# Rescheduling of the attention loop's P-transpose low parts, PSUM split low parts and output row adds across the Pool, Vector and Tensor engines

A Trainium2 kernel in raw Bass, reviewed for correctness before it was run.

## The reference

~~~python
import numpy as np
import jax
import jax.numpy as jnp
def _softmax(x, axis=-1):
    return jax.nn.softmax(x, axis=axis)
def _gelu(x):
    return jax.nn.gelu(x, approximate=True)
def _silu(x):
    return jax.nn.silu(x)
def _sigmoid(x):
    return jax.nn.sigmoid(x)
def _layernorm(x, axis=-1, eps=1e-05):
    m = jnp.mean(x, axis=axis, keepdims=True)
    v = jnp.var(x, axis=axis, keepdims=True)
    return (x - m) / jnp.sqrt(v + eps)
def _scatter_add(tgt, idx, src, axis=0):
    return tgt.at[idx].add(src)
def _segment_sum(src, seg, n):
    return jax.ops.segment_sum(src, seg, n)
kernel_name = 'mk_seq_postln_d1_jaxref_r8_f17f9a'
def setup_inputs(seed: int=0):
    np.random.seed(seed)
    _w = jnp.asarray
    def _L0_attn_setup():
        import jax, jax.numpy as jnp
        import numpy as np
        H, KV, HD, HID = (32, 8, 128, 512)
        THETA, FACTOR, HI_FF, LO_FF, ORIG_MAX = (500000.0, 8.0, 4.0, 1.0, 1024)
        def _llama3_inv_freq():
            inv = 1.0 / THETA ** (np.arange(0, HD, 2, dtype=np.float64) / HD)
            wavelen = 2.0 * np.pi / inv
            low_wl = ORIG_MAX / LO_FF
            high_wl = ORIG_MAX / HI_FF
            smooth = (ORIG_MAX / wavelen - LO_FF) / (HI_FF - LO_FF)
            scaled = np.where(wavelen > low_wl, inv / FACTOR, inv)
            mid = (wavelen <= low_wl) & (wavelen >= high_wl)
            scaled = np.where(mid, (1 - smooth) * inv / FACTOR + smooth * inv, scaled)
            return scaled.astype(np.float32)
        def _rope_cos_sin(T):
            inv = _llama3_inv_freq()
            pos = np.arange(T, dtype=np.float32)
            freqs = pos[:, None] * inv[None, :]
            emb = np.concatenate([freqs, freqs], axis=-1)
            return (jnp.asarray(np.cos(emb)), jnp.asarray(np.sin(emb)))
        def _rotate_half(x):
            x1, x2 = jnp.split(x, 2, axis=-1)
            return jnp.concatenate([-x2, x1], axis=-1)
        key = jax.random.key(seed)
        ks = jax.random.split(key, 5)
        s = 1.0 / np.sqrt(HID)
        return {'x': jax.random.normal(ks[0], (1, 256, HID), jnp.float32), 'wq': jax.random.normal(ks[1], (HID, H * HD), jnp.float32) * s, 'wk': jax.random.normal(ks[2], (HID, KV * HD), jnp.float32) * s, 'wv': jax.random.normal(ks[3], (HID, KV * HD), jnp.float32) * s, 'wo': jax.random.normal(ks[4], (H * HD, HID), jnp.float32) * s}
    _L0_attn_in = _L0_attn_setup()
    def _L0_ffn_setup():
        import jax, jax.numpy as jnp
        import numpy as np
        RMS_EPS = 1e-05
        key = jax.random.key(seed)
        k1, k2, k3, k4 = jax.random.split(key, 4)
        B, S, H, I = (1, 256, 512, 1792)
        x = jax.random.normal(k1, (B, S, H), dtype=jnp.float32)
        ln_w = jnp.ones((H,), dtype=jnp.float32)
        gate_w = jax.random.normal(k2, (I, H), dtype=jnp.float32) * 0.02
        up_w = jax.random.normal(k3, (I, H), dtype=jnp.float32) * 0.02
        down_w = jax.random.normal(k4, (H, I), dtype=jnp.float32) * 0.02
        return {'x': x, 'ln_w': ln_w, 'gate_w': gate_w, 'up_w': up_w, 'down_w': down_w}
    _L0_ffn_in = _L0_ffn_setup()
    _d = {'L0_attn_x': _L0_attn_in['x'], 'L0_attn_wq': _L0_attn_in['wq'], 'L0_attn_wk': _L0_attn_in['wk'], 'L0_attn_wv': _L0_attn_in['wv'], 'L0_attn_wo': _L0_attn_in['wo'], 'L0_ffn_ln_w': _L0_ffn_in['ln_w'], 'L0_ffn_gate_w': _L0_ffn_in['gate_w'], 'L0_ffn_up_w': _L0_ffn_in['up_w'], 'L0_ffn_down_w': _L0_ffn_in['down_w']}
    _x0 = _d['L0_attn_x']
    _d['L0_attn_x'] = jax.random.normal(jax.random.fold_in(jax.random.key(seed), 1), (1, 1024, 512), dtype=_x0.dtype)
    del _x0
    return _d
def reference(L0_attn_x, L0_attn_wq, L0_attn_wk, L0_attn_wv, L0_attn_wo, L0_ffn_ln_w, L0_ffn_gate_w, L0_ffn_up_w, L0_ffn_down_w):
    def _L0_attn_ref(x, wq, wk, wv, wo):
        import jax, jax.numpy as jnp
        import numpy as np
        H, KV, HD, HID = (32, 8, 128, 512)
        THETA, FACTOR, HI_FF, LO_FF, ORIG_MAX = (500000.0, 8.0, 4.0, 1.0, 1024)
        def _llama3_inv_freq():
            inv = 1.0 / THETA ** (np.arange(0, HD, 2, dtype=np.float64) / HD)
            wavelen = 2.0 * np.pi / inv
            low_wl = ORIG_MAX / LO_FF
            high_wl = ORIG_MAX / HI_FF
            smooth = (ORIG_MAX / wavelen - LO_FF) / (HI_FF - LO_FF)
            scaled = np.where(wavelen > low_wl, inv / FACTOR, inv)
            mid = (wavelen <= low_wl) & (wavelen >= high_wl)
            scaled = np.where(mid, (1 - smooth) * inv / FACTOR + smooth * inv, scaled)
            return scaled.astype(np.float32)
        def _rope_cos_sin(T):
            inv = _llama3_inv_freq()
            pos = np.arange(T, dtype=np.float32)
            freqs = pos[:, None] * inv[None, :]
            emb = np.concatenate([freqs, freqs], axis=-1)
            return (jnp.asarray(np.cos(emb)), jnp.asarray(np.sin(emb)))
        def _rotate_half(x):
            x1, x2 = jnp.split(x, 2, axis=-1)
            return jnp.concatenate([-x2, x1], axis=-1)
        B, T, _ = x.shape
        q = (x @ wq).reshape(B, T, H, HD).transpose(0, 2, 1, 3)
        k = (x @ wk).reshape(B, T, KV, HD).transpose(0, 2, 1, 3)
        v = (x @ wv).reshape(B, T, KV, HD).transpose(0, 2, 1, 3)
        cos, sin = _rope_cos_sin(T)
        q = q * cos + _rotate_half(q) * sin
        k = k * cos + _rotate_half(k) * sin
        rep = H // KV
        k = jnp.repeat(k, rep, axis=1)
        v = jnp.repeat(v, rep, axis=1)
        scores = jnp.einsum('bhtd,bhsd->bhts', q, k) * (1.0 / np.sqrt(HD))
        mask = jnp.tril(jnp.ones((T, T), dtype=bool))
        scores = jnp.where(mask, scores, -jnp.inf)
        att = jax.nn.softmax(scores, axis=-1)
        out = jnp.einsum('bhts,bhsd->bhtd', att, v)
        out = out.transpose(0, 2, 1, 3).reshape(B, T, H * HD)
        return out @ wo
    def _L0_ffn_ref(x, ln_w, gate_w, up_w, down_w):
        import jax, jax.numpy as jnp
        import numpy as np
        RMS_EPS = 1e-05
        var = jnp.mean(jnp.square(x), axis=-1, keepdims=True)
        nx = x * jax.lax.rsqrt(var + RMS_EPS) * ln_w
        g = jnp.einsum('bsh,ih->bsi', nx, gate_w)
        u = jnp.einsum('bsh,ih->bsi', nx, up_w)
        return jnp.einsum('bsi,hi->bsh', jax.nn.silu(g) * u, down_w)
    x = L0_attn_x
    x = _layernorm(x + _L0_attn_ref(x, L0_attn_wq, L0_attn_wk, L0_attn_wv, L0_attn_wo), axis=-1)
    x = _layernorm(x + _L0_ffn_ref(x, L0_ffn_ln_w, L0_ffn_gate_w, L0_ffn_up_w, L0_ffn_down_w), axis=-1)
    return x
_drawn_inputs = setup_inputs
def setup_inputs(seed=0):
    import zlib
    import numpy as np
    out = dict(_drawn_inputs(seed))
    spreads = {'L0_ffn_ln_w': (1.0, 0.2)}
    factors = {}
    for name, (base, spread) in spreads.items():
        noise = np.random.default_rng([zlib.crc32(name.encode()), seed]).standard_normal(out[name].shape)
        drawn = base * np.exp(spread * noise) if base else spread * noise
        out[name] = jnp.asarray(drawn.astype(out[name].dtype))
    for name, factor in factors.items():
        out[name] = (out[name] * factor).astype(out[name].dtype)
    return out
~~~

## The kernel before

This version passed the check below.

Parts that the change does not touch are left out, as marked.

~~~python
from contextlib import ExitStack
import concourse.bass as bass
from concourse import mybir
F32 = mybir.dt.float32
F32R = mybir.dt.float32r
BF16 = mybir.dt.bfloat16
ALU = mybir.AluOpType
ACT = mybir.ActivationFunctionType
AX = mybir.AxisListType
P = 128
HEADS, KV_HEADS, HD = 32, 8, 128
T, HID, INTER = 1024, 512, 1792
REP = HEADS // KV_HEADS
NT = T // P
NC = HID // P
HALF = T // 2
HT = NT // 2
GROUPS = KV_HEADS
PAIRS = INTER // (2 * P)
LN_EPS = 1e-5
RMS_EPS = 1e-5
SCALAR_TILES = NT - 1
EARLY_TILES = 2
WARM_UP = 9
MASKED = 3.0e38
QB = P // 4
PITCH = (4, 7)
UNITS = (16, 29)
SENT = ((0, 1), (2, 3), (4, 5), (6,), (7,))
ADDS_BEFORE = 2
KV_AT = {(2, 2): ("k", 0), (3, 2): ("k", 1), (3, 6): ("v", 0), (4, 2): ("v", 1)}
class Tally:
    PER = {
        "tile": REP * NT,
        "head": REP, "pt0": REP * 2, "pt1": REP * 3,
        "x": REP * 4 + 6,
        "copy": REP * 2 + 4,
# ... lines 38 to 51 left out
    def __getitem__(self, kind):
        return self.n[kind] + self.PER[kind] * self.group
    def at(self, kind, local):
        return local + self.PER[kind] * self.group
    def mark(self, name, kind):
        self.marks[name] = (kind, self.n[kind])
    def marked(self, name):
        return self.at(*self.marks[name])
    def add(self, kind, count=1):
        self.n[kind] += count
    def enter(self, group):
        self.group = group
    def leave(self, iterations):
        self.group = 0
        for kind, per in self.PER.items():
            self.n[kind] += per * (iterations - 1)
        for name, (kind, local) in self.marks.items():
            self.marks[name] = (kind, local + self.PER[kind] * (iterations - 1))
def products(kind, half):
    return {"pv": HT * (half + 1), "vt": HT}.get(kind, NC)
def extras(j, i, last=False):
    heads = REP if last else 2 * REP
    if i == 0 and j + 1 < heads:
        return [("q", 0, j + 1, 0, NC)]
    if i == 5 and j + 1 < heads:
        return [("q", 1, j + 1, 0, NC)]
    if (j, i) in KV_AT and not last:
        return [KV_AT[j, i] + (REP, 0, NC)]
    if i == 3 and j > 0:
        return [("pv", 1, j - 1, 0, HT)]
    if i == 4:
        return [("pv", 1, j - 1, HT, NT)] * (j > 0) + [("vt", h, j, 0, HT) for h in range(2)] * (j % REP == 0)
    if i == 7:
        return [("pv", 0, j, 0, HT)]
    return []
def row_tiles(j, i):
    return {1: [0, 1, 2], 2: [3], 6: [4, 5], 7: [6, 7]}.get(i, []) if j > 0 else []
def finished(j, i, last=False):
    return [(kind, half, head) for kind, half, head, _, end in extras(j, i, last) if end == products(kind, half)]
HIGH_AT = ((3, 0), (5, 0), (7, 0), (0, 1), (1, 1))
LOW_AT = {0: (2, 3), 1: (4,)}
ROPE_STEPS = {"sum": 2, "high": 3, "low": 4}
def ropes_due(stage, j, i, last=False):
    def projected(ago):
        jj, ii = divmod(j * NT + i - ago, NT)
        return [unit for unit in (finished(jj, ii, last) if jj >= 0 else []) if unit[0] in "qk"]
    before = sum(len(projected(later)) for later in range(1, ROPE_STEPS[stage]))
    return [unit + (before, before + len(projected(0))) for unit in projected(ROPE_STEPS[stage])]
FIRST_HEAD = [(0, i) for i in range(NT)]
LOOP_STEPS = [(j, i) for j in range(1, REP + 1) for i in range(NT)]
LAST_STEPS = [(j, i) for j in range(1, REP) for i in range(NT)]
X_PARTS = [(0, 0, 1), (0, 1, 2), (0, 2, NC), (1, 0, 2), (1, 2, NC)]
START = [("q", 0), ("k", 0), ("q", 1), ("k", 1), ("v", 0), ("v", 1)]
def score_chunks(i):
    width = P * (i + 1)
    if width <= 512:
        return [(0, 0, width)]
    return [(0, 0, width // 2), (512, width // 2, width // 2)]
def layer_kernel(nc, x, x_t, wq, wk, wv, wo, ln_w, gate_t, up_t, down_t, cos_t, sin_t, out):
    x_v = x.rearrange("b (i p) d -> p (b i) d", p=P)
    out_v = out.rearrange("b (i p) d -> p (b i) d", p=P)
    wq_v = wq.rearrange("(c p) n -> p c n", p=P)
    wk_v = wk.rearrange("(c p) n -> p c n", p=P)
    wv_v = wv.rearrange("(c p) n -> p c n", p=P)
    ln_w_v = ln_w.rearrange("(c p) -> p c", p=P)
    x_t_v = x_t.rearrange("(c p) t -> p c t", p=P)
    gate_v = gate_t.rearrange("(c p) i -> p c i", p=P)
    up_v = up_t.rearrange("(c p) i -> p c i", p=P)
    down_v = down_t.rearrange("(n p) k -> p n k", p=P)
    with ExitStack() as ctx:
        def sb(name, shape, dt=F32):
            return ctx.enter_context(nc.sbuf_tensor(name, [P] + shape, dt))
        def sem(name):
            return ctx.enter_context(nc.semaphore(name))
        y = sb("y", [NT, HID])
        xT_hi, xT_lo = sb("xT_hi", [NC, T], F32R), sb("xT_lo", [NC, T], F32R)
        PT_hi = [sb(f"PT_hi{h}", [4, UNITS[h] * QB], F32R) for h in range(2)]
# ... lines 129 to 152 left out
        def flat(tensor):
            dims = "abc"[:len(tensor.shape) - 1]
            return tensor[:] if len(dims) == 1 else tensor[:].rearrange(f"p {' '.join(dims)} -> p ({' '.join(dims)})")
        def part(tensor, at, shape):
            size = shape[0] * shape[1]
# ... lines 158 to 167 left out
        S = ctx.enter_context(nc.psum_tensor("S", [P, 2, T], F32))
        ACC = ctx.enter_context(nc.psum_tensor("ACC", [P, 4, HALF], F32))
        xbank = [[S[:, c // 2, (c % 2) * HALF:(c % 2 + 1) * HALF] for c in range(NC)],
                 [ACC[:, c] for c in range(NC)]]
        def of_tiles(tensor, tiles, key=None):
            half, first, count = tiles[0] // HT, tiles[0] % HT, len(tiles)
            units = tensor[half][:].rearrange("p a (n i) -> p a n i", i=QB)
            if key is not None:
                at = first * PITCH[half] + key
                return units[:, :, at:at + (count - 1) * PITCH[half] + 1:PITCH[half], :]
# ... lines 178 to 235 left out
        def _(sp):
# ... lines 237 to 261 left out
            def turn_over(k):
                half, tiles = SENT[k][0] // HT, SENT[k]
                cols = slice(tiles[0] % HT * PITCH[half] * QB, (tiles[-1] % HT * PITCH[half] + tiles[-1] + 1) * QB)
                for a in range(4):
                    src = turned[half][a * QB:(a + 1) * QB, :, cols]
                    sp.dma_start(PT_lo[half][:, a, cols].bitcast(F32), src).then_inc(pt_in[k], 16)
            def step(j, i, last=False):
                n.add("tile")
                for k, tiles in enumerate(SENT):
# ... lines 271 to 295 left out
            with sp.Fori(0, GROUPS - 1) as g:
                n.enter(g)
                for j, i in LOOP_STEPS:
                    if i == 1 and j in (1, 3):
                        sp.wait_ge(wo_done, g * REP + j)
                        w_v = wk_v if j == 1 else wv_v
                        sp.dma_start(wkvo_raw[:], w_v[:, :, bass.ds(g * HD + HD, HD)]).then_inc(wkv_in, 16)
                    if i == 0:
                        load_wq(g * REP + (j + 2))
                    if i == 5:
                        load_wo(g * REP + j, *((wkv_done, g * 2 + (3 + j // 2)) if j % 2 else (wo_done, g * REP + j)))
                    step(j, i)
            n.leave(GROUPS - 1)
            for j, i in LAST_STEPS:
                if i == 0 and j + 2 < REP:
                    load_wq((GROUPS - 1) * REP + j + 2)
                if i == 5:
                    load_wo((GROUPS - 1) * REP + j, wo_done, (GROUPS - 1) * REP + j)
                step(j, i, last=True)
                if (j, i) == (REP - 1, 5):
                    sp.wait_ge(pt_in[0], HEADS * 64)
# ... lines 317 to 336 left out
            for t in range(NT):
                sp.wait_ge(*((out_ready, t + 1) if t < SCALAR_TILES else (last_ready, t + 1 - SCALAR_TILES)))
                sp.dma_start(out_v[:, t, :], y[:, t, :]).then_inc(out_done, 16)
            sp.wait_ge(out_done, 16 * NT)
        @block.gpsimd
        def _(pool):
# ... lines 343 to 351 left out
            for half, begin, end in ((0, 1, 4), (0, 11, 12), (1, 5, 7)):
                nc.gpsimd.memset(turned[half][:, :, begin * QB:end * QB], 0.0).then_inc(const_done, 1)
            def split(kind, raw, hi, lo, arrived, done, both=False):
                if both:
                    pool.wait_ge(arrived, n[kind] * 16 + 16)
                    nc.gpsimd.tensor_tensor(hi, raw, zero[:, 0:1].to_broadcast([P, NC * HD]), ALU.add).then_inc(w_hi_done, 1)
                pool.wait_ge(w_hi_done, n["wq"] + n["wo"] + n["wkv"] + 1)
                nc.gpsimd.tensor_tensor(lo, raw, hi.bitcast(F32), ALU.subtract).then_inc(done, 1)
                n.add(kind)
            def split_wq(both=False):
                split("wq", flat(wq_raw), flat(wq_hi), flat(wq_lo), wq_in, wq_done, both)
            def split_wkv(first=False, both=False):
                hi, lo = (wo_hi[:, 1], wo_lo[:, 1]) if first else (flat(wkv_hi), flat(wkv_lo))
                split("wkv", flat(wkvo_raw), hi, lo, wkv_in, wkv_done, both)
            def split_wo():
                slot = n.n["wo"] % 2
                split("wo", flat(wkvo_raw), wo_hi[:, slot], wo_lo[:, slot], wo_in, wo_done)
            def rope_sum(half, ago):
                r, cols = (n.n["rope"] - 1 - ago) % 2, slice(half * HALF, (half + 1) * HALF)
                n.add(f"rot{r}")
                pool.wait_ge(rot_in[r], n[f"rot{r}"] * 32)
                nc.gpsimd.tensor_tensor(qk_raw[:, r], qk_raw[:, r], cos_sb[:, cols], ALU.mult).then_inc(product_done, 1)
                nc.gpsimd.tensor_tensor(rope_s[:, r], rope_s[:, r], sin_sb[:, cols], ALU.mult).then_inc(product_done, 1)
                n.add("product", 2)
                pool.wait_ge(product_done, n["product"])
                nc.gpsimd.tensor_tensor(qk_raw[:, r], qk_raw[:, r], rope_s[:, r], ALU.add).then_inc(rope_sum_done, 1)
            def rope_low(hi, lo, ago=0):
                r = (n.n["rope"] - 1 - ago) % 2
                pool.wait_ge(rope_hi_done, n["rope"] - ago)
                nc.gpsimd.tensor_tensor(lo, qk_raw[:, r], hi.bitcast(F32), ALU.subtract).then_inc(rope_lo_done, 1)
            def k_half(a, slot, half):
                return a[:, bass.ds(slot, 1), half * HALF:(half + 1) * HALF].rearrange("p a b -> p (a b)")
            def qk_halves(kind, half, head, k_slot):
                if kind == "q":
                    return [a[:, half * HALF:(half + 1) * HALF] for a in (Q_hi, Q_lo)]
                return [k_half(a, k_slot, half) for a in (K_hi, K_lo)]
            def pt_low(k):
                pool.wait_ge(pt_hi_done[0], n["pt0"] + 1)
                lo, hi = of_tiles(PT_lo, SENT[k]), of_tiles(PT_hi, SENT[k])
                nc.gpsimd.tensor_tensor(lo, lo.bitcast(F32), hi.bitcast(F32), ALU.subtract).then_inc(pt_lo_done[0], 1)
                n.add("pt0")
            def step(j, i, k_slot, last=False):
                if i == 4 and not last and j in (1, 3):
                    split_wkv()
                for _, half, _, later, _ in ropes_due("sum", j, i, last):
                    rope_sum(half, later)
                for kind, half, head, later, _ in ropes_due("low", j, i, last):
                    rope_low(*qk_halves(kind, half, head, k_slot), later)
                if i == 4:
                    pt_low(0)
                if i == 7:
                    split_wo()
                if i == 6:
                    if not (last and j >= REP - 2):
                        split_wq()
                    pt_low(1)
                for kind, half, head in finished(j, i, last):
                    n.add("rope", kind in "qk")
                    n.add("copy", kind in "qkv")
            pool.wait_ge(wq_done, 1)
            n.add("wq")
            split_wkv(both=True)
            split_wkv(first=True, both=True)
            pool.wait_ge(x_done, 3)
            split_wq(both=True)
            pool.wait_ge(cos_in, 16)
            pool.wait_ge(sin_in, 16)
            pool.wait_ge(rope_lo_done, 4)
            n.add("copy", len(START))
            n.add("rope", 4)
            n.add("rot0", 2)
            n.add("rot1", 2)
            for j, i in FIRST_HEAD:
                step(j, i, 0)
            with pool.Fori(0, GROUPS - 1) as g:
                n.enter(g)
                k_slot = pool.snap((g + 1) % 2)
                for j, i in LOOP_STEPS:
                    step(j, i, k_slot)
            n.leave(GROUPS - 1)
            for j, i in LAST_STEPS:
                step(j, i, 0, last=True)
            def act_low(u, unit_no):
                pool.wait_ge(act_hi_done, unit_no)
                half, i2 = divmod(u, 2)
                cols = slice(half * HALF, (half + 1) * HALF)
                nc.gpsimd.tensor_tensor(act[1][:, i2, cols], rope_s[:, u % 2], act[0][:, i2, cols].bitcast(F32),
                                        ALU.subtract).then_inc(act_lo_done, 1)
            def weight_low(number, raw, w):
                pool.wait_ge(fw_hi_done, number + 1)
                nc.gpsimd.tensor_tensor(w[1], raw, w[0].bitcast(F32), ALU.subtract).then_inc(fw_lo_done, 1)
            def pair(p, last=False):
                for u in range(4):
                    act_low(u, p * 4 + (u + 1))
                    if u == 0:
                        weight_low(p * 3 + 2, down_raw, dT)
                if not last:
                    weight_low(p * 3 + 3, gate_raw, gT)
                    weight_low(p * 3 + 4, up_raw, uT)
            weight_low(0, gate_raw, gT)
            weight_low(1, up_raw, uT)
            with pool.Fori(0, PAIRS - 1) as p:
                pair(p)
            pair(PAIRS - 1, last=True)
        @block.scalar
        def _(act_e):
            n = Tally()
            def exponent(j, i):
# ... lines 460 to 470 left out
                n.add("tile")
            def pt_high(k, head):
                act_e.wait_ge(pt_in[k], head * 64 + 64)
                nc.scalar.activation(of_tiles(PT_hi, SENT[k]), of_tiles(PT_lo, SENT[k]).bitcast(F32),
                                     ACT.Copy).then_inc(pt_hi_done[SENT[k][0] // HT], 1)
# ... lines 476 to 479 left out
            def rope_high(hi, ago=0, summed=qk_raw):
                act_e.wait_ge(rope_sum_done, n["rope"] - ago)
                nc.scalar.activation(hi, summed[:, (n.n["rope"] - 1 - ago) % 2], ACT.Copy).then_inc(rope_hi_done, 1)
            def copy_out(kind, half, start=False):
                act_e.wait_ge(x_done, n["x"] + 1)
                dst, src = qk_raw[:, n.n["rope"] % 2], ACC[:, n.n["x"] % 2 * 2]
                if kind == "v":
                    dst = V_stage[:, half * HALF:(half + 1) * HALF].rearrange("p (k i b) -> p k b i", k=HT, b=4)
                    src = src.rearrange("p (k b i) -> p k b i", k=HT, b=4)
                if kind in "qk" and n.n["rope"] >= 2:
                    act_e.wait_ge(rope_sum_done if start else rope_lo_done, n["rope"] - 1)
                nc.scalar.activation(dst, src, ACT.Copy,
                                     scale=-1.0 if kind == "q" else 1.0).then_inc(copy_done, 1)
                n.add("rope", kind in "qk")
                n.add("x")
            def split_high(kind, half):
                act_e.wait_ge(x_done, n["x"] + 1)
                bank = n.n["x"] % 2 * 2
                if kind == "pv":
                    dst, src = by_query(O_hi, half), by_block(bank)
                else:
                    dst, src = V_hi[:, half * HT:(half + 1) * HT, :].rearrange("p a b -> p (a b)"), ACC[:, bank]
                nc.scalar.activation(dst, src, ACT.Copy).then_inc(split_hi_done, 1)
                n.add("x")
            def step(j, i, k_slot, last=False):
                if not (last and (j, i) == LAST_STEPS[-1]):
                    exponent(j + (i + 1) // NT, (i + 1) % NT)
                for kind, half, head in finished(j, i, last):
                    if kind in "qkv":
                        copy_out(kind, half)
                    else:
                        split_high(kind, half)
                for k, (step_of, ago) in enumerate(HIGH_AT):
                    if i == step_of and j >= ago:
                        pt_high(k, n["head"] - ago)
                if i == 3 and not last and j in (1, 3):
# ... lines 516 to 521 left out
                for kind, half, head, _, later in ropes_due("high", j, i, last):
# ... lines 523 to 525 left out
                    rope_high(hi, later)
            def xT_high(half, count, banks, scale=False):
                for c in range(NC):
                    act_e.wait_ge(xt_done, count + c + 1)
                    nc.scalar.activation(xT_hi[:, c, half * HALF:(half + 1) * HALF], banks[c], ACT.Copy,
                                         scale=ln_w_sb[:, c:c + 1] if scale else 1.0).then_inc(xt_hi_done, 1)
            act_e.wait_ge(wq_in, 16)
            nc.scalar.activation(wq_hi[:], wq_raw[:], ACT.Copy).then_inc(w_hi_done, 1)
# ... lines 534 to 583 left out
            def act_high(p, u):
# ... lines 585 to 587 left out
                nc.scalar.activation(act[0][:, i2, cols], rope_s[:, u % 2], ACT.Copy).then_inc(act_hi_done, 1)
            def pair(p, first=False, last=False):
                for u in range(4):
                    silu(p, u)
# ... lines 592 to 594 left out
                    if u == 0:
                        if not first:
                            act_e.wait_ge(y_done, p * NT + y_base)
                        weight_high(p, 2)
                if not last:
                    weight_high(p + 1, 0)
                    weight_high(p + 1, 1)
# ... lines 602 to 606 left out
            layer_deviation(0)
            split_high("pv", 1)
            rms_deviation(0)
            weight_high(0, 0)
            weight_high(0, 1)
            act_e.wait_ge(ln_w_in, 16)
            xT_high(0, 0, xbank[0], scale=True)
            layer_deviation(1)
            rms_deviation(1)
            pair(0, first=True)
            with act_e.Fori(1, PAIRS - 1) as p:
                pair(p)
            pair(PAIRS - 1, last=True)
            def normalise(t):
                act_e.wait_ge(shift_done, t + 1)
# ... lines 622 to 629 left out
        def _(dve):
# ... lines 631 to 645 left out
            def turn(i, tile):
# ... lines 647 to 650 left out
                nc.vector.transpose(dst.rearrange("p b (r i) -> p r b i", i=QB),
                                    src.rearrange("p (r b i) -> p r b i", b=4, i=QB)).then_inc(turn_done, 1)
            def pt_low(k):
                dve.wait_ge(pt_hi_done[1], n["pt1"] + 1)
                lo, hi = of_tiles(PT_lo, SENT[k]), of_tiles(PT_hi, SENT[k])
                nc.vector.tensor_tensor(lo, lo.bitcast(F32), hi.bitcast(F32), ALU.subtract).then_inc(pt_lo_done[1], 1)
                n.add("pt1")
            def start_low(k):
                dve.wait_ge(rope_hi_done, k + 1)
                kind, half = START[k]
                cols = slice(half * HALF, (half + 1) * HALF)
                hi, lo = [a[:, cols] for a in (Q_hi, Q_lo)] if kind == "q" else [a[:, 0, cols] for a in (K_hi, K_lo)]
                nc.vector.tensor_tensor(lo, start_c[:, k % 2], hi.bitcast(F32), ALU.subtract).then_inc(rope_lo_done, 1)
            def start_rope(k, meanwhile=None):
                half, r = START[k][1], k % 2
                cols = slice(half * HALF, (half + 1) * HALF)
                dve.wait_ge(copy_done, k + 1)
                if k >= 2:
                    dve.wait_ge(rope_lo_done, k - 1)
                nc.vector.tensor_tensor(start_c[:, r], qk_raw[:, r], cos_sb[:, cols], ALU.mult).then_inc(start_product_done, 1)
                if k >= 1:
                    start_low(k - 1)
                if meanwhile:
                    meanwhile()
                dve.wait_ge(rot_in[r], (k // 2 + 1) * 32)
                nc.vector.tensor_tensor(rope_s[:, r], rope_s[:, r], sin_sb[:, cols], ALU.mult).then_inc(start_product_done, 1)
                dve.wait_ge(start_product_done, 2 * k + 2)
                nc.vector.tensor_tensor(start_c[:, r], start_c[:, r], rope_s[:, r], ALU.add).then_inc(rope_sum_done, 1)
            def split_low(kind, half, head):
                dve.wait_ge(split_hi_done, n["split"] + 1)
                bank = n.n["x"] % 2 * 2
                if kind == "pv":
                    (hi, lo), src = [by_query(a, half) for a in (O_hi, O_lo)], by_block(bank)
                else:
                    hi, lo = [a[:, half * HT:(half + 1) * HT, :].rearrange("p a b -> p (a b)") for a in (V_hi, V_lo)]
                    src = ACC[:, bank]
                nc.vector.tensor_tensor(lo, src, hi.bitcast(F32), ALU.subtract).then_inc(split_done, 1)
                n.add("x")
                n.add("split")
                if kind == "pv":
                    reciprocals(head, half)
            def reciprocals(head, half):
                rows = slice(half * HT, (half + 1) * HT)
                nc.vector.reciprocal(row_rcp[:, head % 2, rows], row_sum[:, head % 2, rows]).then_inc(rcp_done, 1)
                n.add("recip")
            def add_rows(t, head):
                dve.wait_ge(y_done, n["y"] + 1)
                dve.wait_ge(rcp_done, n["recip"])
                nc.vector.scalar_tensor_tensor(out=y[:, t, :], in0=ACC[:, 1 + n.n["y"] % 2 * 2],
                                               scalar=row_rcp[:, head % 2, t:t + 1], in1=y[:, t, :],
                                               op0=ALU.mult, op1=ALU.add).then_inc(y_free, 1)
                n.add("y")
            def step(j, i, last=False):
                tile = n.n["tile"] - 1
                if not (last and (j, i) == LAST_STEPS[-1]):
                    maximum((i + 1) % NT)
                turn(i, tile)
                for k in LOW_AT.get(i, ()) if j > 0 else ():
                    pt_low(k)
                for kind, half, head in finished(j, i, last):
                    if kind in ("pv", "vt"):
                        split_low(kind, half, head)
                    else:
                        n.add("x")
                for t in row_tiles(j, i):
                    add_rows(t, j - 1)
            nc.vector.memset(eps_ln[:], LN_EPS).then_inc(eps_done, 1)
            dve.wait_ge(w_hi_done, 1)
            nc.vector.tensor_tensor(wq_lo[:], wq_raw[:], wq_hi[:].bitcast(F32), ALU.subtract).then_inc(wq_done, 1)
            for half in range(2):
                for c in range(NC):
                    dve.wait_ge(xt_hi_done, half * NC + c + 1)
                    cols = slice(half * HALF, (half + 1) * HALF)
                    nc.vector.tensor_tensor(xT_lo[:, c, cols], xT_raw[:, c, cols], xT_hi[:, c, cols].bitcast(F32),
                                            ALU.subtract).then_inc(xt_lo_done, 1)
            dve.wait_ge(const_done, 8)
            dve.wait_ge(cos_in, 16)
            dve.wait_ge(sin_in, 16)
            for k in range(3):
                start_rope(k)
            start_rope(3, meanwhile=lambda: maximum(0))
            start_low(3)
            dve.wait_ge(copy_done, len(START))
            nc.vector.memset(eps_rms[:], RMS_EPS).then_inc(y_free, ADDS_BEFORE)
            n.add("x", len(START))
            for j, i in FIRST_HEAD:
                step(j, i)
            dve.wait_ge(x_in, 16)
            with dve.Fori(0, GROUPS - 1) as g:
                n.enter(g)
                for j, i in LOOP_STEPS:
                    step(j, i)
            n.leave(GROUPS - 1)
            for j, i in LAST_STEPS:
                step(j, i, last=True)
            def product(p, u, first=False):
                dve.wait_ge(silu_done, p * 4 + (u + 1))
                if u >= 2 or not first:
                    dve.wait_ge(act_lo_done, p * 4 + (u - 1))
                nc.vector.tensor_tensor(rope_s[:, u % 2], S[:, u % 2, HALF:2 * HALF], qk_raw[:, u % 2],
# ... lines 751 to 753 left out
                nc.vector.tensor_tensor(y[:, t, :], ACC[:, t % HT], y[:, t, :], ALU.add).then_inc(y_free, 1)
            def pair(p):
                for u in range(4):
                    product(p, u)
                for t in range(NT):
                    down_add(p, t)
            def statistics(t, rows_done):
                dve.wait_ge(y_free, rows_done + ADDS_BEFORE)
                nc.vector.bn_stats(stats[:, t, :], y[:, t, :]).then_inc(stats_done, 1)
            def aggregate(t):
                n.add("stats")
                dve.wait_ge(stats_done, n["stats"])
                nc.vector.bn_aggr(mean_var[:, t, :], stats[:, t, :]).then_inc(var_done, 1)
            def variances(ts, rows_done):
                for t in ts:
                    statistics(t, rows_done)
                for t in ts:
                    aggregate(t)
            def inverses(turn, cols):
                dve.wait_ge(std_done, turn)
                nc.vector.reciprocal(inv_spread[:, cols], spread[:, cols]).then_inc(inv_done, 1)
                dve.wait_ge(inv_done, turn)
            def layer_norm(t):
                return nc.vector.tensor_scalar(y[:, t, :], y[:, t, :], mean_var[:, t, 0:1], inv_spread[:, t:t + 1],
                                               ALU.subtract, ALU.mult)
            def rms_norm(t):
                nc.vector.tensor_scalar(nx[t], y[:, t, :], inv_spread[:, t:t + 1], None, ALU.mult).then_inc(nx_done, 1)
            def xT_low(half):
                for c in range(NC):
                    dve.wait_ge(xt_hi_done, (2 + half) * NC + c + 1)
                    cols = slice(half * HALF, (half + 1) * HALF)
                    nc.vector.scalar_tensor_tensor(out=xT_lo[:, c, cols], in0=xbank[half][c], scalar=ln_w_sb[:, c:c + 1],
                                                   in1=xT_hi[:, c, cols].bitcast(F32), op0=ALU.mult,
                                                   op1=ALU.subtract).then_inc(xt_lo_done, 1)
            tiles = [range(HT), range(HT, NT)]
            cols = [slice(0, HT), slice(HT, NT)]
            dve.wait_ge(ln_w_in, 16)
            for t in tiles[0]:
                add_rows(t, REP - 1)
            variances(tiles[0], n["y"])
            for k in (2, 3, 4):
                pt_low(k)
            inverses(1, cols[0])
            for t in tiles[0]:
                if t == 2:
                    split_low("pv", 1, REP - 1)
                layer_norm(t).then_inc(ln_done, 1)
            for t in (4, 5):
                add_rows(t, REP - 1)
            inverses(2, cols[0])
            for t in tiles[0]:
                rms_norm(t)
            for t in (6, 7):
                add_rows(t, REP - 1)
            y_base = n["y"]
            xT_low(0)
            variances(tiles[1], y_base)
            inverses(3, cols[1])
            for t in tiles[1]:
                layer_norm(t).then_inc(ln_done, 1)
            inverses(4, cols[1])
            for t in tiles[1]:
                rms_norm(t)
            product(0, 0, first=True)
            xT_low(1)
            for u in range(1, 4):
                product(0, u, first=True)
            for t in range(NT):
                down_add(0, t)
            with dve.Fori(1, PAIRS - 1) as p:
                pair(p)
            def inverse(t):
                dve.wait_ge(std_done, 5 + t)
                nc.vector.reciprocal(inv_spread[:, t:t + 1], spread[:, t:t + 1]).then_inc(inv_done, 1)
            def finish(t):
                dve.wait_ge(inv_done, 5 + t)
                if t < SCALAR_TILES:
                    nc.vector.scalar_tensor_tensor(out=shift[:, t:t + 1], in0=mean_var[:, t, 0:1], scalar=-1.0,
                                                   in1=inv_spread[:, t:t + 1], op0=ALU.mult, op1=ALU.mult).then_inc(shift_done, 1)
                else:
                    layer_norm(t).then_inc(last_ready, 1)
            for u in range(3):
                product(PAIRS - 1, u)
            early = range(EARLY_TILES)
            for t in range(NT):
# ... lines 839 to 841 left out
                if t > EARLY_TILES:
                    for done in early if t == EARLY_TILES + 1 else [t - 2]:
                        finish(done)
                if t > 0:
                    aggregate(t - 1)
                statistics(t, y_base + (PAIRS - 1) * NT + t + 1)
                if t >= EARLY_TILES:
                    for done in early if t == EARLY_TILES else [t - 1]:
                        inverse(done)
            aggregate(NT - 1)
# ... lines 852 to 855 left out
        def _(pe):
            n = Tally()
            def product(dst, a, b, start, stop):
                nc.tensor.matmul(dst, a[0], b[0], start=start, stop=False)
                nc.tensor.matmul(dst, a[0], b[1], start=False, stop=False)
                return nc.tensor.matmul(dst, a[1], b[0], start=False, stop=stop)
            def scores(j, i, k_slot):
                slot = n.n["tile"] % 2
# ... lines 864 to 868 left out
                for col, key, width in score_chunks(i):
                    dst = S[:, slot, col:col + width]
                    k = [a[:, bass.ds(k_slot, 1), key:key + width].rearrange("p a b -> p (a b)") for a in (K_hi, K_lo)]
                    nc.tensor.matmul(dst, q[0], k[0], start=True, stop=False)
                    nc.tensor.matmul(dst, q[0], k[1], start=False, stop=False)
                    last = nc.tensor.matmul(dst, q[1], k[0], start=False, stop=True)
                last.then_inc(score_done, 1)
                n.add("tile")
            def other(kind, half, head, begin, end, start=False):
                bank = n.n["x"] % 2 * 2
                acc, count = ACC[:, bank], products(kind, half)
                if begin == 0 and ("bank", bank) in n.marks:
                    pe.wait_ge(copy_done if n.marks["bank", bank][0] == "copy" else split_done, n.marked(("bank", bank)))
                if begin == 0 and kind in "qkv":
                    if kind == "q":
                        pe.wait_ge(wq_done, n["wq"] + 1)
                    else:
                        pe.wait_ge(wkv_done, n["wkv"] + 1)
                for k in range(begin, end):
                    if start and kind == "q":
                        pe.wait_ge(xt_lo_done, half * NC + k + 1)
                    if kind in "qkv":
                        w = (wq_hi, wq_lo) if kind == "q" else (wkv_hi, wkv_lo)
                        if start and kind == "v":
                            w = [a[:, 1].rearrange("p (c n) -> p c n", n=HD) for a in (wo_hi, wo_lo)]
                        cols = slice(half * HALF, (half + 1) * HALF)
# ... lines 895 to 899 left out
                    if kind == "pv":
                        first = max(0, k - HT * half)
                        if k == 0:
                            pe.wait_ge(pt_lo_done[half], (n[f"pv{half}"] + 1) * (2 + half))
                        pts = [of_tiles(pt, range(half * HT + first, half * HT + HT), k) for pt in (PT_hi, PT_lo)]
                        last = product(acc.rearrange("p (a u i) -> p a u i", a=4, i=QB)[:, :, first:, :],
# ... lines 906 to 921 left out
            def rows(t):
                if t % HT == 0:
                    pe.wait_ge(split_done, n.marked(("pv", t // HT)))
                pe.wait_ge(wo_done, n["wo"] + 1)
                pe.wait_ge(y_free, n["y"] + (ADDS_BEFORE - 1))
                cols, slot = slice(t * P, (t + 1) * P), n.n["wo"] % 2
                o, w = (O_hi[:, cols], O_lo[:, cols]), (wo_hi[:, slot], wo_lo[:, slot])
                product(ACC[:, 1 + n.n["y"] % 2 * 2], o, w, True, True).then_inc(y_done, 1)
                n.add("y")
                n.add("wo", t == NT - 1)
            def step(j, i, slots, last=False):
                if not (last and (j, i) == LAST_STEPS[-1]):
                    following = j + (i + 1) // NT
# ... lines 935 to 948 left out
            for _ in range(WARM_UP):
                nc.tensor.matmul(ACC[:, 1, 0:P], ident[:], ident[:], start=True, stop=True).then_inc(warm_done, 1)
            pe.wait_ge(warm_done, WARM_UP)
            for u, (kind, half) in enumerate(START):
# ... lines 953 to 964 left out
            for j, i in LAST_STEPS:
                step(j, i, ((GROUPS - 1) % 2, 0), last=True)
            def gate_up(p, u, first=False):
                half, i2 = divmod(u, 2)
                if u >= 2 or not first:
# ... lines 970 to 1035 left out
_INS = ['L0_attn_x', 'L0_attn_wq', 'L0_attn_wk', 'L0_attn_wv', 'L0_attn_wo',
        'L0_ffn_ln_w', 'L0_ffn_gate_w', 'L0_ffn_up_w', 'L0_ffn_down_w']
def kernel(**inputs):
# ... lines 1039 to 1052 left out
    for name, a in arrays.items():
        args.append(nc.dram_tensor(name, a.shape, mybir.dt.from_np(a.dtype), kind="ExternalInput").ap())
    args.append(nc.dram_tensor("out_0_dram", (1, T, HID), F32, kind="ExternalOutput").ap())
# ... lines 1056 to 1059 left out
~~~

## The change

The change spreads the Vector engine's work more evenly over the steps of a head. The second-half `pt_low` calls move to one per step, the output rows are added two per step, and the low part of each PV or V-transpose split is taken one step after its product, so that the Vector engine does not stall on the Scalar engine's high part. The Pool engine takes its two `pt_low` calls first in steps 4 and 5, ahead of rope and weight splits, so the PV products have their inputs sooner.

~~~diff
--- before.py
+++ after.py
@@ -84,13 +84,13 @@
     if i == 7:
         return [("pv", 0, j, 0, HT)]
     return []
 def row_tiles(j, i):
-    return {1: [0, 1, 2], 2: [3], 6: [4, 5], 7: [6, 7]}.get(i, []) if j > 0 else []
+    return {1: [0, 1], 2: [2, 3], 6: [4, 5], 7: [6, 7]}.get(i, []) if j > 0 else []
 def finished(j, i, last=False):
     return [(kind, half, head) for kind, half, head, _, end in extras(j, i, last) if end == products(kind, half)]
 HIGH_AT = ((3, 0), (5, 0), (7, 0), (0, 1), (1, 1))
-LOW_AT = {0: (2, 3), 1: (4,)}
+LOW_AT = {0: (2,), 1: (3,), 2: (4,)}
 ROPE_STEPS = {"sum": 2, "high": 3, "low": 4}
 def ropes_due(stage, j, i, last=False):
     def projected(ago):
         jj, ii = divmod(j * NT + i - ago, NT)
@@ -390,22 +390,20 @@
                 lo, hi = of_tiles(PT_lo, SENT[k]), of_tiles(PT_hi, SENT[k])
                 nc.gpsimd.tensor_tensor(lo, lo.bitcast(F32), hi.bitcast(F32), ALU.subtract).then_inc(pt_lo_done[0], 1)
                 n.add("pt0")
             def step(j, i, k_slot, last=False):
+                if i in (4, 5):
+                    pt_low(i - 4)
                 if i == 4 and not last and j in (1, 3):
                     split_wkv()
                 for _, half, _, later, _ in ropes_due("sum", j, i, last):
                     rope_sum(half, later)
                 for kind, half, head, later, _ in ropes_due("low", j, i, last):
                     rope_low(*qk_halves(kind, half, head, k_slot), later)
-                if i == 4:
-                    pt_low(0)
+                if i == 6 and not (last and j >= REP - 2):
+                    split_wq()
                 if i == 7:
                     split_wo()
-                if i == 6:
-                    if not (last and j >= REP - 2):
-                        split_wq()
-                    pt_low(1)
                 for kind, half, head in finished(j, i, last):
                     n.add("rope", kind in "qk")
                     n.add("copy", kind in "qkv")
             pool.wait_ge(wq_done, 1)
@@ -699,20 +697,22 @@
                 nc.vector.scalar_tensor_tensor(out=y[:, t, :], in0=ACC[:, 1 + n.n["y"] % 2 * 2],
                                                scalar=row_rcp[:, head % 2, t:t + 1], in1=y[:, t, :],
                                                op0=ALU.mult, op1=ALU.add).then_inc(y_free, 1)
                 n.add("y")
+            def splits(j, i, last=False):
+                for kind, half, head in finished(j, i, last) if j >= 0 else ():
+                    if kind in ("pv", "vt"):
+                        split_low(kind, half, head)
+                    else:
+                        n.add("x")
             def step(j, i, last=False):
                 tile = n.n["tile"] - 1
                 if not (last and (j, i) == LAST_STEPS[-1]):
                     maximum((i + 1) % NT)
                 turn(i, tile)
                 for k in LOW_AT.get(i, ()) if j > 0 else ():
                     pt_low(k)
-                for kind, half, head in finished(j, i, last):
-                    if kind in ("pv", "vt"):
-                        split_low(kind, half, head)
-                    else:
-                        n.add("x")
+                splits(*((j, i - 1) if i else (j - 1, NT - 1)), last)
                 for t in row_tiles(j, i):
                     add_rows(t, j - 1)
             nc.vector.memset(eps_ln[:], LN_EPS).then_inc(eps_done, 1)
             dve.wait_ge(w_hi_done, 1)
@@ -786,8 +786,9 @@
                                                    in1=xT_hi[:, c, cols].bitcast(F32), op0=ALU.mult,
                                                    op1=ALU.subtract).then_inc(xt_lo_done, 1)
             tiles = [range(HT), range(HT, NT)]
             cols = [slice(0, HT), slice(HT, NT)]
+            splits(*LAST_STEPS[-1], last=True)
             dve.wait_ge(ln_w_in, 16)
             for t in tiles[0]:
                 add_rows(t, REP - 1)
             variances(tiles[0], n["y"])
~~~

## The check

The check is the build for the chip, then a run in the instruction-level simulator with its race detector on. The run must end, and the outputs must be finite and agree with the reference within bounds. The ways it can end:

A. it passes
B. a data race: two accesses to the same memory (SBUF, PSUM or DRAM) that nothing orders, a PSUM bank conflict among them
C. a semaphore race: a wait that different increments can meet, or an increment or clear that is not ordered with a wait and can change what the wait sees
D. deadlock or hang: instructions wait on each other for ever, whether the build finds the cycle, the simulator stops, or the run times out
E. NaN or inf turns up in an output or on the way
F. wrong values: finite, but they differ from the reference by more than the check allows
G. a read of memory that was never written or still holds another tile's data, or an access out of bounds
H. the build refuses the kernel: no space, an operand or instruction that the hardware rules do not allow, or a check of the builder such as low-precision accumulation
I. the chip stops the program with an error

## The review, before the run

Each engine runs its own in-order stream here, so each moved wait must be checked against what the waiting engine still owes the others.

**Delayed splits, bookkeeping (safe).** `splits(*((j, i - 1) if i else (j - 1, NT - 1)), last)` shifts the sequence by one step.
- At the top of each trip, (1,0) handles `finished(0, 7)`, which is `pv 0` of head 0. On later trips the true predecessor is (4,7), `pv 0` of head 4. Kind, half and `head % 2` agree.
- Per-trip totals stay at 22 for `x`, and `split` and `recip` are unchanged.
- The first head gets `()` from `j >= 0`. The tail call `splits(*LAST_STEPS[-1], last=True)` takes the final `pv 0`.

**Reciprocals and rows (safe).** Half 0 is inverted in step 0, before rows 0 and 1 in step 1. Half 1 is inverted in step 5, before rows 4 and 5 in step 6. `row_sum` is double-buffered by head and is overwritten much later. `rows` and `add_rows` keep the same order, and the two-bank `y_free` count is unaffected by 2+2 instead of 3+1.

**`pt_low` on Vector (safe).** Tiles k=2, 3, 4 run in steps 0, 1, 2. Their `pt_high` runs in steps 7, 0, 1 on Scalar. PV half 1 starts in step 3 and needs three increments, which are issued by step 2.

**`pt_low` on Pool (safe).** k=1 in step 5 waits for Scalar's step 5. Scalar's `copy_out` of q1 comes first there and needs `rope_lo_done` of two ropes back. That `rope_low` is issued by Pool step 4 at the latest (q0 when j=2 or 3). The order of the wkv, wq and wo splits is unchanged, so the shared `w_hi_done` counts hold.

**PSUM banks of `other` (least trusted).** Products alternate between two banks, `bank = n.n["x"] % 2 * 2`. A new product waits for its bank's previous user through `pe.wait_ge(copy_done if ... else split_done, n.marked(("bank", bank)))`. A delayed `split_low` therefore delays when Tensor may go on.

For most heads the next use of a split bank is far enough away:
- `pv 1` ends in step 4, and its bank is next used in step 6 or 7.
- `pv 0` ends in step 7, and its bank is next used in step 2 or 3 of the next head.

The exception is j=4 inside the loop, where `j % REP == 0`. `extras(4, 4)` gives `pv 1` (second part), `vt 0` and `vt 1` in one step. Numbering the products of that head from a:
- q0 = a, v1 = a+1
- pv1 = a+2, vt0 = a+3, vt1 = a+4

So vt1 takes pv1's bank, and Tensor must wait in step (4,4) for `split_done` of pv1.

Before the change, Vector did that split in its step (4,4), after `maximum(5)`. The scores of tile 5 come from Tensor's same step and must precede `vt 1`, or the old version would have hung.

Now the split is in Vector's step (4,5), behind `maximum((i + 1) % NT)`, which is `maximum(6)`. That needs the scores of tile (4,6). Tensor issues those in step (4,5), one tile ahead (`following = j + (i + 1) // NT`), after the `vt 1` on which it is blocked. The cycle is:
- Tensor `vt 1` waits for `split_done` from `split_low(pv 1)`.
- `split_low(pv 1)` is queued behind `maximum(6)`.
- `maximum(6)` waits for scores (4,6).
- Scores (4,6) are queued behind `vt 1`.

Scalar cannot help, since its part only raises `split_hi_done`. The first head escapes because `pv 1` is absent at j=0: vt1 follows q0 in its bank, and Scalar copies q0 out. The stop comes in the first trip of the loop, at j=4.

The bodies of Tensor's `step` and of `maximum` are partly hidden. The shared step numbering, the one-tile lead and the final-step guard all fit this order. If the bank wait did not cover pv1, a race on the bank would follow instead.

**Numerics, shapes, dtypes.** No operand, shape or arithmetic changes, and no new reads of unwritten memory appear.

Chances: A 5%, B 3%, C 1%, D 89%, E 0.5%, F 0.5%, G 0.5%, H 0.3%, I 0.2%.

Forecast: D.

## The result

The version deadlocked.

~~~text
DeadlockException: Deadlock detected!
simulate(): machine quiescent with 15 timeline(s) still parked — deadlock:
  core 0 I-1518: parked on SemWait { wait: SyncWait { sync_type: semaphore, id: 139, ant_name: Some("x_done"), wait_mode: sem_ge_reg, wait_value: None, wait_reg: Some("Activation_tmp_1515") }, receive_overhead_ns: 8 }
  core 0 I-1520: parked on DeviceAcquire { device: Engine { engine: Activation, component: WAIT_STAGE }, role: OTHER, parts: DeviceParts { mask: 65535, mode: 0 } }
  core 0 I-2410: parked on SemWait { wait: SyncWait { sync_type: semaphore, id: 125, ant_name: Some("score_done"), wait_mode: sem_ge_reg, wait_value: None, wait_reg: Some("DVE_tmp_2407") }, receive_overhead_ns: 11 }
  core 0 I-373: parked on SemWait { wait: SyncWait { sync_type: semaphore, id: 128, ant_name: Some("turn_done"), wait_mode: sem_ge_reg, wait_value: None, wait_reg: Some("SP_tmp_370") }, receive_overhead_ns: 0 }
  core 0 I-4033: parked on DeviceAcquire { device: Engine { engine: PE, component: WAIT_STAGE }, role: OTHER, parts: DeviceParts { mask: 65535, mode: 0 } }
  core 0 I-4033: parked on SemWait { wait: SyncWait { sync_type: semaphore, id: 142, ant_name: Some("split_done"), wait_mode: sem_ge_reg, wait_value: None, wait_reg: Some("PE_tmp_4030") }, receive_overhead_ns: 29 }
  core 0 I-4034: parked on DeviceAcquire { device: Engine { engine: PE, component: WAIT_STAGE }, role: OTHER, parts: DeviceParts { mask: 65535, mode: 0 } }
  core 0 I-4035: parked on DeviceAcquire { device: Engine { engine: PE, component: WAIT_STAGE }, role: OTHER, parts: DeviceParts { mask: 65535, mode: 0 } }
  core 0 I-4036: parked on DeviceAcquire { device: Engine { engine: PE, component: WAIT_STAGE }, role: OTHER, parts: DeviceParts { mask: 65535, mode: 0 } }
  core 0 I-4038: parked on DeviceAcquire { device: Engine { engine: PE, component: WAIT_STAGE }, role: OTHER, parts: DeviceParts { mask: 65535, mode: 0 } }
  core 0 I-5260: parked on DeviceAcquire { device: Engine { engine: Pool, component: WAIT_STAGE }, role: OTHER, parts: DeviceParts { mask: 65535, mode: 0 } }
  core 0 I-875: parked on SemWait { wait: SyncWait { sync_type: semaphore, id: 134, ant_name: Some("pt_hi_done0"), wait_mode: sem_ge_reg, wait_value: None, wait_reg: Some("Pool_tmp_872") }, receive_overhead_ns: 35 }
  Core 0: DVE waits for PE, PE waits for DVE.
  The program has branches, so an instruction said to be still to come may never run.
[cut]
~~~

## The repair

A later version passed the same check. Against the failing version:

~~~diff
--- before.py
+++ after.py
@@ -67,26 +67,26 @@
             self.n[kind] += per * (iterations - 1)
         for name, (kind, local) in self.marks.items():
             self.marks[name] = (kind, local + self.PER[kind] * (iterations - 1))
 def products(kind, half):
     return {"pv": HT * (half + 1), "vt": HT}.get(kind, NC)
 def extras(j, i, last=False):
     heads = REP if last else 2 * REP
     if i == 0 and j + 1 < heads:
         return [("q", 0, j + 1, 0, NC)]
-    if i == 5 and j + 1 < heads:
-        return [("q", 1, j + 1, 0, NC)]
+    if i == 5:
+        return [("q", 1, j + 1, 0, NC)] * (j + 1 < heads) + [("vt", h, j, 0, HT) for h in range(2)] * (j % REP == 0)
     if (j, i) in KV_AT and not last:
         return [KV_AT[j, i] + (REP, 0, NC)]
     if i == 3 and j > 0:
         return [("pv", 1, j - 1, 0, HT)]
     if i == 4:
-        return [("pv", 1, j - 1, HT, NT)] * (j > 0) + [("vt", h, j, 0, HT) for h in range(2)] * (j % REP == 0)
+        return [("pv", 1, j - 1, HT, NT)] * (j > 0)
     if i == 7:
         return [("pv", 0, j, 0, HT)]
     return []
 def row_tiles(j, i):
     return {1: [0, 1], 2: [2, 3], 6: [4, 5], 7: [6, 7]}.get(i, []) if j > 0 else []
 def finished(j, i, last=False):
     return [(kind, half, head) for kind, half, head, _, end in extras(j, i, last) if end == products(kind, half)]
 HIGH_AT = ((3, 0), (5, 0), (7, 0), (0, 1), (1, 1))
 LOW_AT = {0: (2,), 1: (3,), 2: (4,)}
~~~

## Which parts matter

Each of these was run through the same check:

- only the part of the repair at lines 76 to 77 (from `if i == 5 and j + 1 < heads:`) of the failing version: deadlocked, as before
- only the part of the repair at lines 83 to 83 (from `return [("pv", 1, j - 1, HT, NT)] * (j > 0) + [("vt", h, j, 0, HT) for`) of the failing version: read memory that it had not written, or went out of bounds ("RuntimeError: Attempt to read data for sbuf tensor V_hi (id: 19) accessed memory that's uninitialized")

## Why

**The lines.** The fault comes from moving one call past a wait. Vector's `step` now runs `splits(*((j, i - 1) if i else (j - 1, NT - 1)), last)`. A split of products finished in step i is therefore issued in step i+1, after that step's `maximum((i + 1) % NT)`. Before the change it came in step i, after `maximum` of tile i+1.

**The bank.** `other` alternates two banks through `n.n["x"] % 2 * 2`, and a product starting on a bank waits for that bank's last user. In the loop at j=4 the products finish in this order:
- q0 in step 0: number a
- v1 in step 2: a+1
- pv1 in step 4: a+2
- vt0 and vt1, also in step 4: a+3 and a+4

So vt1 takes the bank of pv1 and waits for `split_done` of pv1.

**Code order on each engine.**
- Tensor, step (4,4): scores (4,5), second part of pv1, vt0, vt1. Step (4,5) then begins with scores (4,6).
- Vector, step (4,4): `maximum(5)`, `turn`, and an empty split, since nothing finishes in (4,3). Step (4,5): `maximum(6)`, `turn`, then `split_low` of pv1.

Tensor's `vt 1` waits for `split_low` of pv1, which stands behind `maximum(6)`. That waits for scores (4,6), which stand behind `vt 1`.

Tensor's `step` is partly left out above. That scores (4,5) precede `vt 1` follows from the earlier version: with `vt 1` first, `maximum(5)` would already have blocked the split of pv1.

**The message.** It shows PE parked on `split_done`, DVE on `score_done`, and "DVE waits for PE, PE waits for DVE". The other waits fit as followers:
- Activation on `x_done` fits `split_high` of vt1.
- SP on `turn_done` fits the `turn` behind `maximum(6)`.
- Pool on `pt_hi_done0` fits `pt_low(1)` in step 5, whose `pt_high` Scalar has not reached.

The message names no trip. By the code the cycle closes on every trip, so the first one stops.

The first head has no pv1. There vt1 follows q0 in its bank, and Scalar's copy frees it.

**The repair.** It moves vt0 and vt1 from step 4 to step 5, after q1. At j=4 the numbers become pv1 a+2, q1 a+3, vt0 a+4, vt1 a+5.
- vt0 now waits for the split of pv1 in step (4,5), after Tensor has issued scores (4,6). `maximum(6)` can finish, so the split runs and vt0 goes on.
- vt1 waits for Scalar's copy of q1 instead.
- `pv 0` in step 7 waits for the split of vt0. That split now falls in Vector step 6 behind `maximum(7)`, whose scores Tensor issued in step 6.

This cures the cycle in code order; it does not depend on timing.

**What the part runs decide.** Both places are needed.
- With only lines 76 to 77, step 4 still issues vt0 and vt1 behind pv1, and the run deadlocked as before.
- With only line 83, no V transpose is issued anywhere, and the run stopped on unwritten `V_hi`. In code order the first product to read it is `pv 0` of the first head, ahead of any step with j=4. That run alone therefore does not show the cycle gone.

In the last group's steps j runs from 1 to 3, so the added `vt` term is empty there.

**What has nothing to do with it.** The new `row_tiles` and `LOW_AT`, Pool's reordering and the tail call `splits(*LAST_STEPS[-1], last=True)` all stay in the passing version. The delayed split stays too: it closed the cycle with the old place of vt1 and passes with the new one. Taking the splits back into their own step should also break the cycle (not run).

**Not settled.** The values of the parked waits are in registers that are not printed, so the exact tile is a count from the code. Where the 76-to-77 run parked is not shown.

## On a chip

It would hang on a chip too, because the cycle lies in the program's own semaphore waits and in-order engine streams, and not in a rule of the checker. The Trainium skill's page "Debugging Trainium Hangs" lists an unsatisfiable set of semaphore waits among the causes of a hang, ending in an execute timeout; no chip run is shown.

## The review in hindsight

The review was right, in letter and in mechanism. The deciding step was to number the products of the one crowded step: "pv1 = a+2, vt0 = a+3, vt1 = a+4", hence "vt1 takes pv1's bank". It then put the moved split in its new place in Vector's stream, "behind `maximum((i + 1) % NT)`, which is `maximum(6)`", and Tensor's scores (4,6) behind `vt 1`. Both parked waits in the message, `split_done` on PE and `score_done` on DVE, are the two it named.

It also handled the left-out body of Tensor's `step` soundly. It used the fact that the earlier version passed to infer that the scores precede `vt 1`, and said that the body was partly hidden.

Its list of safe items (counts per trip, reciprocals, `pt_low` on both engines) is borne out by the repair, which leaves all of them in place and passes. No real flaw stands out.

## What to carry to other kernels

When a call that frees a buffer is moved later in one engine's stream, list every wait it now stands behind, and check that none of those waits needs work queued behind the buffer's next user on another engine. Count the buffer's users in the busiest step, not the usual one: here only the step with three products reused a bank within the same step. When work is moved between steps, the removal and the addition belong together; one alone here kept the deadlock and the other left `V_hi` unwritten.
